# A change to a kernel

A Trainium2 kernel in raw Bass. Each change is traced through the code before it is run; then its result is given, and at the end why.

## The inputs

The reference program's inputs, by name, type and shape:

~~~text
x: float32 [3125, 128]
src: int32 [100000]
dst: int32 [100000]
edge_type_8: int32 [100000]
L0_gnn_ctx: float32 [1, 64]
L0_gnn_W1: float32 [128, 128]
L0_gnn_b1: float32 [128]
L0_gnn_W2: float32 [128, 128]
L0_gnn_b2: float32 [128]
L0_gnn_Wg: float32 [64, 128]
L0_gnn_bg: float32 [128]
L0_gnn_Wb: float32 [64, 128]
L1_gnn_w1: float32 [8, 128, 128]
L1_gnn_sl1: float32 [128, 128]
L1_gnn_b1: float32 [128]
L1_gnn_w2: float32 [8, 128, 128]
L1_gnn_sl2: float32 [128, 128]
L1_gnn_b2: float32 [128]
~~~

## The kernel

This version passes the check below. Parts that the changes do not touch are left out, as marked.

~~~python
import concourse.bass as bass
from concourse import mybir
from contextlib import ExitStack
N_NODES, D, R, CTX = 3125, 128, 8, 64
E = 100000
P = 128
TILES = -(-N_NODES // P)
NP = TILES * P
LAST = N_NODES - (TILES - 1) * P
BATCH = 1024
CH = BATCH // P
NB = -(-E // BATCH)
# ... lines 13 to 15 left out
W = 64
# ... lines 17 to 20 left out
BANK = 512
NBLK = -(-NP // BANK)
PARTS = 3
EARLY_SUMS = 4
BLOCK_ORDER = ((1, 2, 3, 4, NBLK - 1, NBLK - 2, 0), (0, NBLK - 2, *range(1, NBLK - 2), NBLK - 1))
# ... lines 26 to 28 left out
PAIR = 2
# ... lines 30 to 37 left out
HOT_RING = 2
# ... lines 39 to 41 left out
HALF = 32
HCOLS = HALF * R
RSTRIP = 2 * PAIR
# ... lines 45 to 63 stand in the diff
FAST_STAGES, FAST_BANKS = 6, 4
WIN_BANK = 6
# ... lines 66 to 76 left out
assert tuple(g for s in PREP_SETS for g in s) == tuple(range(GROUPS))
# ... lines 78 to 80 left out
class Gathers:
    def __init__(self, first_node):
        self.first_node = first_node
        self.first = (first_node - BACK) // PER_CHUNK + 1
        self.slots = -(-(CHUNKS - self.first) // CH)
        whole = NP - LAST_BLOCK
        self.blocks = [(a, min(a + BANK, whole)) for a in range(first_node, whole, BANK)] + [(whole, NP)]
# ... lines 88 to 101 left out
    def chunks(self, batch):
        first = self.first + CH * batch
        return first, min(CH, CHUNKS - first)
class Made:
    def __init__(self, slots):
        pairs, others = USED // 2, MADE - USED
        self.buffer, self.number, self.made, self.tenant, begin = [0, 1], [0, 1], [2], [None, None], []
        for w in range(pairs):
            begin.append(HSTRIPS * len(self.number))
            own, held = 2 * ((w + 1) % 2), w - 1 if w else None
# ... lines 112 to 118 left out
            if w + 1 < pairs:
                for place in places:
                    self.tenant.append(held if place not in self.buffer[begin[w] // HSTRIPS:] else None)
                    self.buffer.append(place)
# ... lines 123 to 136 stand in the diff
        self.steps = [range(a, b) for a, b in zip(cuts, cuts[1:])] + [range(0)]
        self.quad_slot = [next(s for s, r in enumerate(self.steps) if begin[2 * i + 2] - 1 in r) for i in range(USED // 4)]
# ... lines 139 to 147 left out
def tile_order(gathers, quad_slots):
# ... lines 149 to 151 left out
    at, waiting = {}, sorted(ends)
# ... lines 153 to 155 left out
    return at, [t for _, t in waiting]
def products(slow):
    plan, g, q = [], 0, 0
    for layer in range(4):
# ... lines 160 to 166 left out
                    q += kind == "table"
        plan.append(rows)
# ... lines 169 to 179 stand in the diff
        def sb(name, shape, dt=f32):
            place[name] = nc.sbuf_base
            return stack.enter_context(nc.sbuf_tensor(name, shape, dt))
        def sb_over(name, shape, dt, under, at=0):
            return nc.alloc_sbuf_tensor_at(name, shape, dt, offset=-(-place[under] // 32) * 32 + at)
        def sem(name):
            return stack.enter_context(nc.semaphore(name))
        raw = sb("raw", [P, 8, BATCH])
        raw_cols = raw[:, :, :].rearrange("p a e -> p (a e)")
        dst_i = raw_cols[0:NB, 0:BATCH + 1].bitcast(i32)
        src_i = raw_cols[0:NB, BATCH + 1:2 * BATCH + 1].bitcast(i32)
        rel_i = raw_cols[0:NB, 2 * BATCH + 1:3 * BATCH + 1].bitcast(i32)
        inside, clamped = raw[0:NB, 4, :], raw[0:NB, 5, :]
        parts = raw_cols[:, 0:PARTS * NP // 2].bitcast(bf16).rearrange("p (c t f) -> p c t f", c=PARTS, t=TILES)
        rest = raw[:, 5:7, :].rearrange("p a (h e) -> p (a h) e", h=2)
        chunk_base = raw[:, 7, 0:EDGE_COLS]
        row_sums = sb("row_sums", [NB, 2])
        edge_mem = sb("edges", [P, 2 * EDGE_COLS + NP // 2])
        edges = edge_mem[:, 0:EDGE_ARRAYS * EDGE_COLS].rearrange("p (a b c) -> p a b c", a=EDGE_ARRAYS, c=CH)
        flag_i = sb("flag_i", [1, 1], i32)
# ... lines 200 to 203 left out
        node_id = sb("node_id", [P, NP + W])
        edge_f = node_id[0:NB, 0:EDGE_ARRAYS * BATCH].rearrange("p (a e) -> p a e", a=EDGE_ARRAYS)
        cell_h = sb("cell_h", [P, WIN], f16)
        rel_cols = sb("rel_cols", [P, 2, RSTRIPS], f16)
# ... lines 208 to 218 left out
        xn = sb("xn", [P, TILES, D])
        xT = sb("xT", [P, NP])
        tin = sb("tin", [P, NP])
        acc = sb("acc", [P, NP + W])
# ... lines 223 to 230 left out
        blocks = sb("blocks", [P, 2, TILES * BANK], f16)
        strip_row = blocks[:, 0, 0:STRIPS]
        before = blocks[:, 1, 0:FIRST_COLS * STRIPS].rearrange("p (j s) -> p j s", j=FIRST_COLS)
        blocks_flat = blocks[:, :, :].rearrange("p a b -> p (a b)")
        loop_mem = blocks_flat.bitcast(f32)
# ... lines 236 to 241 left out
        HALF_COLS = TILES * HCOLS
        hot_mem = sb("hot_mem", [P, HALF_COLS], f16)
        PAIR_COLS = 2 * CH * P
        low_hot = hot_mem[:, 0:HOT_RING * PAIR_COLS].rearrange("p (u s n e) -> p u s n e", u=HOT_RING, s=CH, e=2)
        cell_hot = hot_mem[:, HOT_RING * PAIR_COLS:HOT_RING * (PAIR_COLS + 2 * CH * GKEYS)]\
# ... lines 247 to 255 stand in the diff
        row_i = edges[:, ROW, :, :].rearrange("p b c -> p (b c)").bitcast(i32)
        parts2 = [hot_mem[:, c * NP:(c + 1) * NP].bitcast(bf16) for c in range(2)]\
            + [edge_mem[:, 2 * EDGE_COLS:2 * EDGE_COLS + NP // 2].bitcast(bf16)]
        fast_stage = node_id[:, 0:FAST_STAGES * BANK].rearrange("p (s n) -> p s n", s=FAST_STAGES)
        LOW_TILES = (NP // 2 // D, BATCH // D)
        high3_mem = sb_over("high3", [P, TILES, D], f32r, "dinv")
        low3_mem = [sb_over("low3_edges", [P, LOW_TILES[0], D], f32r, "edges", 4 * 2 * EDGE_COLS),
                    sb_over("low3_raw", [P, LOW_TILES[1], D], f32r, "raw", 4 * 7 * BATCH),
                    sb("low3", [P, TILES - sum(LOW_TILES), D], f32r)]
        conv_mem = [sb_over("conv_hots", [P, CONV // 2, 2 * HCOLS], f32r, "hot_mem"),
                    sb_over("conv_raw", [P, CONV // 2, 2 * HCOLS], f32r, "raw", 4 * 8 * HCOLS)]
# ... lines 267 to 272 stand in the diff
        gate = sb("gate", [P, 1])
        shift = sb("shift", [P, 1])
# ... lines 275 to 280 left out
        std = sb("std", [P, TILES])
        rstd = sb("rstd", [P, TILES])
        ps = stack.enter_context(nc.psum_tensor("ps", [P, 8, BANK], f32))
# ... lines 284 to 293 left out
        keys_ready, rel_keys_ready, keys_turned, cols_copied = (
# ... lines 295 to 306 left out
        feat_done, high_ready, rest_ready, mid_ready, low_ready = (
            sem(n) for n in ("feat_done", "high_ready", "rest_ready", "mid_ready", "low_ready"))
# ... lines 309 to 313 left out
        got_rows = [sem(f"got_rows{u}") for u in range(GATHERS)]
        gather_summed, gather_out = sem("gather_summed"), sem("gather_out")
        rhots_ready, rstrip_counted, rstrip_copied = sem("rhots_ready"), sem("rstrip_counted"), sem("rstrip_copied")
        halves_stored = [sem(f"halves_stored{r}") for r in range(RINGS)]
        halves_loaded = [sem(f"halves_loaded{r}") for r in range(RINGS)]
        half_summed, half_copied = sem("half_summed"), sem("half_copied")
# ... lines 320 to 325 stand in the diff
            sem(n) for n in ("sum_ready", "sum_turned", "spread_ready", "group_normed"))
        root_ready = sem("root_ready")
# ... lines 328 to 332 left out
        XG = -(-TILES // 4)
        EDGE_LOADS, W_LOADS = 9, 14
        CTX_BANK, DEG_BANK, KEY_BANK, COUNT_BANK, FAULT_BANK = 4, 4, 6, 7, 5
        TURN_BANK, SPREAD_BANK, FEAT_BANK = 4, 5, 6
        SUM_BANK, QUAD_BANK, ROW_BANK, GATHER_BANK = 4, 5, 6, 7
# ... lines 338 to 351 left out
        def node_tiles(b):
            return range(4 * b, min(4 * b + 4, TILES))
# ... lines 354 to 378 left out
        def blocks_stored(eng):
            for u in range(2):
                eng.wait_ge(counts_stored[u], 16 * len(range(u, NBLK, 2)))
        def fast_tables_stored(eng):
            for s in range(FAST_STAGES):
                eng.wait_ge(stored[s], 16 * len(range(s, 2 * TILES, FAST_STAGES)))
        def tables_stored(eng, slow, layer):
            stores = 1 + max(q for _, kind, _, q in products(slow)[layer] if kind == "table")
            for s in range(STAGES):
                eng.wait_ge(stored[s], 16 * len(range(s, stores, STAGES)))
# ... lines 389 to 391 left out
        slots2, slots3 = gathers[2].slots, gathers[3].slots
        made = Made(slots2)
        sums3, quads3 = spread_sums(slots3)
        tile_at, tiles_left = tile_order(gathers[2], made.quad_slot)
# ... lines 396 to 402 stand in the diff
        first_pair = {2: 0, 3: PAIRS2}
        first_quad = {2: 0, 3: USED // 4}
# ... lines 405 to 433 left out
        def key_events_at(h):
            at = []
            for e, (kind, g) in enumerate(key_events):
# ... lines 437 to 441 left out
                if h == when:
                    at.append(e)
# ... lines 444 to 450 stand in the diff
            return [j for j in range(MADE) if HSTRIPS * j + HSTRIPS - 1 in made.steps[s]]
        def row_step(s):
# ... lines 453 to 459 stand in the diff
        def sums3_done(s):
            return [w for w, _, end in sums3[s] if end == TILES]
        def wide(i):
# ... lines 463 to 471 stand in the diff
            if t < LOW_TILES[0]:
                return low3_mem[0][:, t, :]
            t -= LOW_TILES[0]
# ... lines 475 to 481 stand in the diff
                for r in (2 * (u % 2), 2 * (u % 2) + 1):
                    eng.wait_ge(halves_loaded[r], 16 * (u // 2))
            if i >= CONV:
                eng.wait_ge(tile_summed, i - CONV + 1)
# ... lines 486 to 499 left out
        def split_block(n):
            return n % XG if n < XG else BLOCK_ORDER[n // XG - 1][n % XG]
        def split_features(n):
            b = split_block(n)
            if n >= 2 * XG:
                return xn[:, node_tiles(b)[0]:node_tiles(b)[-1] + 1, :].rearrange("p t f -> p (t f)")
            return ps[:, FEAT_BANK + n % 2 if n < XG else n % XG % 4, 0:block_width(b)]
        def split_parts(n):
            b = split_block(n)
            if n // XG == 1:
                return [part[:, b * BANK:b * BANK + block_width(b)] for part in parts2]
            return parts_of(node_tiles(b))
# ... lines 512 to 521 left out
        def _(sp):
# ... lines 523 to 561 left out
            def store_rows(r):
                for h in range(2):
                    sp.wait_ge(row_second if h else row_first, r + 1)
                    sp.dma_start(table_rows(1, row_order[r], h), stage3[:, (2 * r + h) % STAGES3, :])\
                        .then_inc(stored3[(2 * r + h) % STAGES3], 16)
            def load_pair(p):
                sp.wait_ge(act_wide, (TILES * (p - 1) + 1) // 2)
                sp.wait_ge(dve_wide, TILES * (p - 1) // 2)
                for h in range(2):
                    r = 2 * (p % 2) + h
                    sp.dma_start(halves[r], rcounts_dram[2 * PAIR_ORDER3[p] + h, :, :]).then_inc(halves_loaded[r], 16)
            def relational():
                for s in range(slots2):
                    if s - 1 in tile_at:
                        store_rows(row_number[tile_at[s - 1]])
                    for j in halves_done(s):
                        if made.number[j] // 2 in STAY:
# ... lines 579 to 585 stand in the diff
                    store_rows(row_number[t])
                at = 0
# ... lines 588 to 594 left out
                sp.wait_ge(out_stored, 16 * sum(1 + (TILES - 1 in e[3] and len(e[3]) > 1) for e in finals))
            def store_final(f):
# ... lines 597 to 599 left out
                if whole:
                    sp.dma_start(out[whole[0] * P:(whole[-1] + 1) * P, :].rearrange("(t p) f -> p t f", p=P),
                                 xn[:, whole[0]:whole[-1] + 1, :]).then_inc(out_stored, 16)
# ... lines 603 to 632 left out
        def _(pool):
# ... lines 634 to 670 left out
            def rest_of(slow):
# ... lines 672 to 678 left out
                if not slow:
                    pool.wait_ge(edges_copied, CH)
                    for layer in (2, 3):
# ... lines 682 to 686 left out
                        for n in range(gathers[layer].slots):
# ... lines 688 to 691 left out
                            first, chunks = gathers[layer].chunks(n)
# ... lines 693 to 727 left out
            branch(pool, rest_of)
        @block.scalar
# ... lines 730 to 735 stand in the diff
                if kind == "strips":
# ... lines 737 to 746 stand in the diff
                    act.wait_ge(counts_stored[b % 2], 16 * (b // 2))
                    if b - 2 in BLOCK_ORDER[0][:EARLY_SUMS]:
                        act.wait_ge(block_summed, BLOCK_ORDER[0].index(b - 2) + 1)
# ... lines 750 to 753 left out
            def copy_early(i):
                b = sum_block[i]
                act.wait_ge(block_summed, i + 1)
                nc.scalar.activation(acc[:, b * BANK:(b + 1) * BANK], ps[:, DEG_BANK + i % 2, 0:BANK], ACT.Copy).then_inc(early_copied, 1)
            def copy_x(g):
                n = block_width(g)
                act.wait_ge(x_turned, g + 1)
                nc.scalar.activation(xT[:, g * BANK:g * BANK + n], ps[:, TURN_BANK, 0:n], ACT.Copy).then_inc(x_copied, 1)
            def copy_dinv(g):
                n = block_width(g)
                act.wait_ge(dinv_spread, g + 1)
                nc.scalar.activation(dinv[:, g * BANK:g * BANK + n], ps[:, SPREAD_BANK, 0:n], ACT.Copy).then_inc(dinv_copied, 1)
            def high_part(n):
                if n < 2 * XG:
# ... lines 768 to 774 stand in the diff
            for h in range(PAIRS):
                for e in key_events_at(h):
# ... lines 777 to 797 left out
            def rest_of(slow):
# ... lines 799 to 808 left out
                def turn_counts(k):
                    j, q = k // HSTRIPS, k % HSTRIPS
# ... lines 811 to 821 stand in the diff
                        if q % 2:
                            act.wait_ge(product_done, q + 1)
                            if q >= FAST_STAGES:
                                act.wait_ge(stored[q % FAST_STAGES], 16 * (q // FAST_STAGES))
                            nc.scalar.activation(fast_stage[:, q % FAST_STAGES, :], ps[:, q % FAST_BANKS, :], ACT.Copy).then_inc(act_evac, 1)
                            if 1 <= early_strip(q) <= EARLY_STRIPS:
                                turn_counts(early_strip(q) - 1)
                def gcn_layers():
# ... lines 830 to 832 left out
                    for s in range(XG + 3):
# ... lines 834 to 836 left out
                            copy_table(s - 3)
                        if 1 <= s < XG:
# ... lines 839 to 845 stand in the diff
                            continue
                        act.wait_ge(product_done, g + 1)
                        if kind == "table":
# ... lines 849 to 851 left out
                            nc.scalar.activation(stage[:, q % STAGES, 0:n], ps[:, g % TBANKS, 0:n], ACT.Copy).then_inc(act_evac, 1)
                        else:
                            n = block_width(k)
                            own = acc[:, k * BANK:k * BANK + n]
                            if layer < 2:
                                nc.scalar.activation(own, ps[:, g % TBANKS, 0:n], ACT.Copy).then_inc(act_evac, 1)
# ... lines 858 to 861 left out
                def widen_until(end):
# ... lines 863 to 878 stand in the diff
                    nc.scalar.activation(tin[:, t * QUAD:(t + 1) * QUAD], ps[:, QUAD_BANK, 0:QUAD], ACT.Relu,
# ... lines 880 to 887 left out
                def high_tile(r, bank):
                    act.wait_ge(tile_turned, r + 1)
                    nc.scalar.activation(high3(row_order[r]), ps[:, bank, 0:P], ACT.Copy).then_inc(tile_high, 1)
                def second_rows(r, bank):
                    act.wait_ge(row_product, 2 * r + 2)
                    if 2 * r + 1 >= STAGES3:
                        done, n = row_stored(r, 1)
                        act.wait_ge(done, n)
                    nc.scalar.activation(stage3[:, (2 * r + 1) % STAGES3, :], ps[:, bank, :], ACT.Copy).then_inc(row_second, 1)
                def group_root(f):
# ... lines 898 to 903 stand in the diff
                        if before_ is not None:
                            high_tile(before_, QUAD_BANK)
# ... lines 906 to 911 stand in the diff
                            for q in blocks_done(2, s):
                                end_block(2, q)
                        if before_ is not None and row_step(s) is None:
                            second_rows(before_, ROW_BANK)
                        for q in blocks_done(2, s) if made.steps[s] else ():
# ... lines 917 to 922 stand in the diff
                        second_rows(r, TAIL_BANKS[2 * n + 1])
# ... lines 924 to 959 left out
        def _(pe):
# ... lines 961 to 1068 left out
            def rest_of(slow):
# ... lines 1070 to 1099 left out
                def sum_counts(i):
# ... lines 1101 to 1109 left out
                    first = True
                    for s, own in enumerate(BLOCK_ORDER[0]):
# ... lines 1112 to 1115 left out
                        for t in node_tiles(own):
                            for c in range(PARTS):
                                part = parts2[c][:, t * P:(t + 1) * P] if layer else parts[:, c, t, :]
                                nc.tensor.matmul(total, part, buffer_of(i)[:, t * n:(t + 1) * n], start=first, stop=False)
                                first = False
# ... lines 1121 to 1139 left out
                def count_rstrip(k):
                    if k == 0:
                        pe.wait_ge(block_read, 2 * NBLK)
# ... lines 1143 to 1153 stand in the diff
                    for q, (t, h) in enumerate(fast_rows[p], rows_before(p)):
                        if q >= FAST_BANKS:
# ... lines 1156 to 1186 left out
                def table_products(layer):
                    left = layer_in[layer]
                    pe.wait_ge(tin_ready, layer + 1)
                    for g, kind, k, q in plan[layer]:
# ... lines 1191 to 1201 left out
                        else:
                            t, h = k // 2, k % 2
                            last = nc.tensor.matmul(ps[:, bank, :], left[:, t * P:(t + 1) * P],
# ... lines 1205 to 1221 stand in the diff
                            pe.wait_ge(row_first, TILES)
                            pe.wait_ge(row_second, TILES)
                        if u >= 2:
                            pe.wait_ge(half_copied, PAIRS2 + u - 1)
# ... lines 1226 to 1230 left out
                    nc.tensor.matmul(ps[:, u % 2, 0:2 * HCOLS], low3(t), wide_tile(i), start=False, stop=(k == TILES - 1)).then_inc(tile_summed, 1)
                def add_message(layer, s, i):
                    own = gathers[layer]
# ... lines 1234 to 1282 left out
                def second_row(r):
                    pe.wait_ge(row_first, r + 1)
                    row_products(r, 1, ROW_BANK)
                def relational():
                    for s in range(slots2):
# ... lines 1288 to 1306 left out
                        if s in tile_at:
# ... lines 1308 to 1311 left out
                            if r:
                                pe.wait_ge(tile_low, r)
# ... lines 1314 to 1319 stand in the diff
                    for n, t in enumerate(tiles_left):
                        r = row_number[t]
# ... lines 1322 to 1366 left out
        def _(dve):
# ... lines 1368 to 1465 left out
            def pair_hots(h):
                u, first = h % HOT_RING, 2 * CH * h
# ... lines 1468 to 1471 left out
                for hot, n, a in ((low_hot, P, 0), (cell_hot, GKEYS, 1)):
                    keys = hot_cols[:, a, first:first + 2 * CH].rearrange("p (s e) -> p s e", e=2)
# ... lines 1474 to 1476 left out
            def find_flag():
# ... lines 1478 to 1485 left out
                nc.vector.tensor_tensor(flag_i[:, :], sums[:, 0:1], sums[:, 1:2], ALU.mult).then_inc(mode_ready, 1)
            def scale_x(g):
# ... lines 1488 to 1490 left out
                nc.vector.tensor_tensor(tin[:, at], xT[:, at], dinv[:, at], ALU.mult).then_inc(scaled, 1)
# ... lines 1492 to 1497 stand in the diff
            for h in range(PAIRS):
# ... lines 1499 to 1509 left out
                if h == GATE_AT + 2:
                    dve.wait_ge(gate_ready, 1)
                    nc.vector.scalar_tensor_tensor(out=shift[:, :], in0=cols[:, 1:2], scalar=gate[:, 0:1], in1=ps[:, CTX_BANK, 1:2],
                                                   op0=ALU.mult, op1=ALU.add).then_inc(shift_ready, 1)
# ... lines 1514 to 1528 left out
            def rest_of(slow):
# ... lines 1530 to 1622 left out
                def gcn_layers():
# ... lines 1624 to 1638 left out
                    for s in range(XG + 3):
# ... lines 1640 to 1644 left out
                            copy_table(s - 3)
                        if 1 <= s < XG:
# ... lines 1647 to 1654 stand in the diff
                    then(nc.vector.scalar_tensor_tensor(out=acc[:, cut], in0=acc[:, cut], scalar=SLOPE, in1=acc[:, cut],
                                                        op0=ALU.mult, op1=ALU.max))
# ... lines 1657 to 1662 left out
                if slow:
# ... lines 1664 to 1673 left out
                    nc.vector.tensor_tensor(tin[:, :], xT[:, :], dinv[:, :], ALU.mult).then_inc(tin_ready, 1)
                def table_copies(layer):
                    for g, kind, k, q in plan[layer]:
# ... lines 1677 to 1684 left out
                        else:
                            n = block_width(k)
                            own = acc[:, k * BANK:k * BANK + n]
                            if layer < 2:
                                nc.vector.tensor_copy(own, ps[:, g % TBANKS, 0:n]).then_inc(dve_evac, 1)
                            else:
# ... lines 1691 to 1702 stand in the diff
                    if m >= ONEHOTS:
                        dve.wait_ge(batch_done, m - ONEHOTS + 1)
                    nc.vector.tensor_tensor(nodehot[:, m % ONEHOTS, 0:chunks, :], cell_h[:, 0:WIN].unsqueeze(1).to_broadcast([P, chunks, WIN]),
                                            spread(chunk_of[DST][:, first:first + chunks], WIN), ALU.is_equal).then_inc(node_hots, 1)
# ... lines 1707 to 1711 left out
                    nc.vector.tensor_copy(stage3[:, (2 * r) % STAGES3, :], ps[:, bank, :]).then_inc(row_first, 1)
                def low_tile(r, bank):
# ... lines 1714 to 1725 stand in the diff
                    _, is_block, i, _ = finals[f]
# ... lines 1727 to 1747 left out
                def relational():
                    for k in range(early_strip(2 * TILES), EARLY_STRIPS + HOTS - 1):
                        strip_hots(k)
                    dve.wait_ge(low_ready, 3 * XG)
                    node_onehots(2, 0)
                    for s in range(slots2):
                        if s - 1 in tile_at:
                            first_rows(row_number[tile_at[s - 1]], ROW_BANK)
                        if s - 1 in tile_at:
                            low_tile(row_number[tile_at[s - 1]], QUAD_BANK)
# ... lines 1758 to 1763 stand in the diff
                            copy_sums2(u)
                        if s + 1 < slots2:
# ... lines 1766 to 1834 left out
~~~

## The check

Each version is built for the chip and then run in the instruction-level simulator with its race detector on. The run must end, and the outputs must be finite and agree with the reference within bounds. A version can fail by a data race, a semaphore race, a deadlock, NaN or inf, wrong values, a read of memory that it has not written, or a refusal by the build. The simulator fills memory that was never written with NaN and refuses most reads of bytes that still belong to an earlier tile.

## Change 1, to the kernel above

~~~diff
--- before.py
+++ after.py
@@ -45,19 +45,23 @@
 HSTRIPS = HALF // RSTRIP
 RKEYS = R * TILES
 RCELLS = PAIR * RKEYS
-USED, MADE = 40, 56
+USED, MADE = 44, 56
 LAST_BLOCK = 256
 RGROUPS = -(-MADE * HALF // (PAIR * P))
 RSTRIPS = RGROUPS * P
 REL_TURNS = [range(a, min(a + 4, RGROUPS)) for a in range(0, RGROUPS, 4)]
 PER_CHUNK = 4
 BACK, WIN = 32, 64
-GATHERS, ONEHOTS, HOTS, RINGS = 6, 4, 3, 4
+GATHERS, ONEHOTS, HOTS, RINGS = 6, 4, 4, 4
 AHEAD = 2
 QUAD = 4 * HALF
 STAGES3 = 4
 CONV = 12
 AHEAD_CONV = CONV - 2
+LANE = HCOLS // 2
+ABOVE = 2.0 ** 8
+BELOW = 2.0 ** -1
+WIDE2, LEAD2 = 8, 2
 EARLY_STRIPS, EARLY_FROM = 12, 3
 STAGES = 8
 TBANKS = 6
@@ -123,14 +127,14 @@
                     self.number.append(2 * (w + 1) + place % 2)
                 self.made.append(len(self.number))
         assert len(self.number) == MADE and sorted(self.number) == list(range(MADE))
-        n, gap = TILES * PARTS, 1
+        n, gap = TILES, 1
         begin.append(max(HSTRIPS * MADE, begin[-1] + 2 * HSTRIPS))
         self.pieces = [[] for _ in range(begin[-1])]
         for w in range(pairs):
             own = begin[w + 1] - begin[w] - gap
             for i in range(own):
                 self.pieces[begin[w] + gap + i].append((w, n * i // own, n * (i + 1) // own))
-        cost = [max(5, 2 + sum(b - a for _, a, b in p)) if k >= EARLY_STRIPS else 0 for k, p in enumerate(self.pieces)]
+        cost = [max(10, 4 + 5 * sum(b - a for _, a, b in p)) if k >= EARLY_STRIPS else 0 for k, p in enumerate(self.pieces)]
         until = [sum(cost[:k]) for k in range(len(cost) + 1)]
         steps, slots = len(self.pieces), slots - 1
         cuts = [0] + [next(k for k in range(steps + 1) if until[k] * slots >= until[steps] * min(s + 1, slots)) for s in range(1, slots + 1)]
@@ -169,11 +173,11 @@
     return plan
 def gnn_kernel(nc, x, src, dst, rel, ctx_in, W1, b1, W2, b2, Wg, bg, Wb, w1, sl1, rb1, w2, sl2, rb2, out):
     f32, i32, f16, bf16 = mybir.dt.float32, mybir.dt.int32, mybir.dt.float16, mybir.dt.bfloat16
-    f32r = mybir.dt.float32r
+    f32r, u16, u8 = mybir.dt.float32r, mybir.dt.uint16, mybir.dt.uint8
     ALU, ACT, AX = mybir.AluOpType, mybir.ActivationFunctionType, mybir.AxisListType
     table_gcn = nc.dram_tensor("table_gcn", (NP, D), f32).ap()
     tables_rel = [nc.dram_tensor(f"table_rel{n}", (NP * R, D), f32).ap() for n in range(2)]
-    rcounts_dram = nc.dram_tensor("rcounts", (MADE, P, TILES * HCOLS), f16).ap()
+    rcounts_dram = nc.dram_tensor("rcounts", (MADE, P, TILES * LANE), u16).ap()
     counts_dram = [nc.dram_tensor(f"counts{b}", (P, TILES, block_width(b)), f16).ap() for b in range(NBLK)]
     with ExitStack() as stack:
         place = {}
@@ -247,9 +251,12 @@
             .rearrange("p (u s n e) -> p u s n e", u=HOT_RING, s=CH, e=2)
         rlow_hot = hot_mem[:, 0:HOTS * 2 * P].rearrange("p (u n c) -> p u n c", u=HOTS, c=2)
         rcell_hot = hot_mem[:, HOTS * 2 * P:HOTS * 2 * (P + RCELLS)].rearrange("p (u n c) -> p u n c", u=HOTS, c=2)
-        halves = [blocks_flat[:, r * HALF_COLS:(r + 1) * HALF_COLS] for r in range(RINGS)]
-        half_pairs = [blocks[:, u, :].rearrange("p (h n) -> p h n", h=2) for u in range(2)]
-        nodehot = raw[:, 5:7, :].rearrange("p a (u c w) -> p (a u) c w", u=2, c=CH)
+        HALF_WORDS = TILES * LANE
+        halves = [blocks_flat[:, r * HALF_WORDS:(r + 1) * HALF_WORDS].bitcast(u16) for r in range(RINGS)]
+        half_words = [half.rearrange("p (t w) -> p t w", t=TILES) for half in halves]
+        half_lanes = [blocks_flat[:, 2 * u * HALF_WORDS:2 * (u + 1) * HALF_WORDS].bitcast(u8)
+                      .rearrange("p (h t w l) -> p h t l w", h=2, t=TILES, l=2) for u in range(2)]
+        nodehot = loop_mem[:, RINGS * HALF_WORDS // 2:RINGS * HALF_WORDS // 2 + ONEHOTS * CH * WIN].rearrange("p (u c w) -> p u c w", u=ONEHOTS, c=CH)
         stage3 = xn[:, :, :].rearrange("p t f -> p (t f)")[:, 0:STAGES3 * BANK].rearrange("p (u n) -> p u n", u=STAGES3)
         relsums = {2: xn[:, :, :].rearrange("p t f -> p (t f)")[:, STAGES3 * BANK:STAGES3 * BANK + 4 * HCOLS].rearrange("p (u n) -> p u n", u=4),
                    3: raw_cols[:, 0:8 * HCOLS].rearrange("p (u n) -> p u n", u=8)}
@@ -267,6 +274,9 @@
         got = [m[:, u * CH * D:(u + 1) * CH * D].rearrange("p (c f) -> p c f", c=CH) for m in (node_id, acc) for u in range(3)]
         wg1, wg2, ws1, ws2 = (sb(n, [P, D]) for n in ("wg1", "wg2", "ws1", "ws2"))
         wr1, wr2 = (sb(n, [P, R, D]) for n in ("wr1", "wr2"))
+        high2_mem = sb_over("high2", [P, TILES, D], f32r, "raw")
+        low2_mem = sb_over("low2", [P, TILES, D], f32r, "raw", 4 * TILES * D)
+        wide2_mem = sb_over("wide2", [P, WIDE2, 2 * HCOLS], f32r, "blocks", 2 * RINGS * HALF_WORDS + 4 * ONEHOTS * CH * WIN)
         wgate, wbias = (sb(n, [CTX, D]) for n in ("wgate", "wbias"))
         cols = sb("cols", [P, 5])
         ctx_c = sb("ctx_c", [CTX, 1])
@@ -320,6 +330,7 @@
         quad_summed, quad_out = sem("quad_summed"), sem("quad_out")
         tile_turned, tile_high, tile_low = (sem(n) for n in ("tile_turned", "tile_high", "tile_low"))
         act_wide, dve_wide, tile_summed = sem("act_wide"), sem("dve_wide"), sem("tile_summed")
+        act_wide2, dve_wide2 = sem("act_wide2"), sem("dve_wide2")
         row_product, row_first, row_second = sem("row_product"), sem("row_first"), sem("row_second")
         stored3 = [sem(f"stored3_{u}") for u in range(STAGES3)]
         sum_ready, sum_turned, spread_ready, group_normed = (
@@ -396,7 +407,7 @@
         row_order = [t for _, t in sorted(tile_at.items())] + tiles_left
         row_number = {t: r for r, t in enumerate(row_order)}
         TAIL_BANKS = (2, 3, ROW_BANK, 1)
-        assert len(tiles_left) == 2 and slots2 - 1 not in tile_at
+        assert len(tiles_left) == 2
         first_batch = {2: 0, 3: slots2}
         first_block = {2: 0, 3: len(gathers[2].blocks)}
         PAIRS2 = USED // 2
@@ -444,7 +455,7 @@
             return at
         assert KEYS_TURNED[3] + len(PREP_SETS[3]) // 2 <= RELS_TURNED < TURN_AT and FLAG_AT < TURN_AT
         def strip_bank(k):
-            return DEG_BANK if k < EARLY_STRIPS else 2 * (k % 2)
+            return DEG_BANK + k % 2 if k < EARLY_STRIPS else k % 4
         def strip_pair(k):
             return made.number[k // HSTRIPS] * (HALF // PAIR) + 2 * (k % HSTRIPS)
         def halves_done(s):
@@ -453,7 +464,7 @@
             steps = made.steps[s]
             return steps[(len(steps) - 1) // 2] if steps and s - 1 in tile_at else None
         def sums_done(pieces):
-            return [w for w, _, end in pieces if end == TILES * PARTS]
+            return [w for w, _, end in pieces if end == TILES]
         steps_until = [TILES + sum(b - a for t in range(s) for _, a, b in sums3[t]) for s in range(slots3 + 1)]
         STEPS3 = TILES * (MADE // 2)
         assert steps_until[-1] == STEPS3
@@ -463,9 +474,28 @@
             return (dve_wide if i % 2 else act_wide), i // 2 + 1
         def wide_tile(i):
             return conv_mem[i % CONV // (CONV // 2)][:, i % (CONV // 2), :]
+        def in_lanes(tile):
+            return tile.rearrange("p (h l w) -> p h l w", h=2, l=2)
         def narrow_tile(i):
-            u, t = i // TILES, row_order[i % TILES]
-            return half_pairs[u % 2][:, :, t * HCOLS:(t + 1) * HCOLS]
+            return half_lanes[i // TILES % 2][:, :, row_order[i % TILES], :, :]
+        def by_dve2(i):
+            return i % 3 == 2
+        def wide2(i):
+            return (dve_wide2, i // 3 + 1) if by_dve2(i) else (act_wide2, i // 3 * 2 + i % 3 + 1)
+        def wide_tile2(i):
+            return wide2_mem[:, i % WIDE2, :]
+        def narrow_tile2(i):
+            return half_lanes[i // TILES % 2][:, :, i % TILES, :, :]
+        def wait_to_widen2(eng, i):
+            eng.wait_ge(rstrip_copied, HSTRIPS * made.made[i // TILES])
+            if i >= WIDE2:
+                eng.wait_ge(half_summed, i - WIDE2 + 1)
+        def tiles_until(k):
+            return sum(b - a for pieces in made.pieces[:k + 1] for _, a, b in pieces)
+        def high2(t):
+            return high2_mem[:, t, :]
+        def low2(t):
+            return low2_mem[:, t, :]
         def high3(t):
             return high3_mem[:, t, :]
         def low3(t):
@@ -475,7 +505,7 @@
             return low3_mem[1][:, t, :] if t < LOW_TILES[1] else low3_mem[2][:, t - LOW_TILES[1], :]
         def wait_to_widen(eng, i, first):
             if first:
-                eng.wait_ge(half_summed, PAIRS2)
+                eng.wait_ge(half_summed, TILES * PAIRS2)
                 eng.wait_ge(rstrip_copied, MADE * HSTRIPS)
             u = i // TILES
             if u >= 2 and (i % TILES) < 2:
@@ -579,7 +609,9 @@
                             continue
                         sp.wait_ge(rstrip_copied, HSTRIPS * (j + 1))
                         sp.dma_start(rcounts_dram[made.number[j], :, :], halves[made.buffer[j]]).then_inc(halves_stored[made.buffer[j]], 16)
-                sp.wait_ge(half_summed, PAIRS2)
+                if slots2 - 1 in tile_at:
+                    store_rows(row_number[tile_at[slots2 - 1]])
+                sp.wait_ge(half_summed, TILES * PAIRS2)
                 for r in range(RINGS):
                     sp.wait_ge(halves_stored[r], 16 * (made.buffer.count(r) - 1))
                 for t in tiles_left:
@@ -730,6 +762,10 @@
         def _(act):
             act.wait_ge(patterns_ready, 5)
             nc.scalar.activation(warm[:, :], strip_node[:, 0:1], ACT.Copy)
+            def in_halves(strips):
+                return strips.rearrange("p (j l q) -> p j q l", l=2, q=HSTRIPS)
+            def lane_keys(a, first, end):
+                return rel_cols[:, a, first * P:end * P].rearrange("p (j q l) -> p j q l", l=2, q=HSTRIPS)
             def copy_columns(e):
                 kind, n = key_events[e]
                 act.wait_ge(keys_turned, e + 1)
@@ -737,10 +773,10 @@
                     keys = ps[:, KEY_BANK, 0:2 * P].rearrange("p (a s) -> p a s", a=2)
                     nc.scalar.activation(hot_cols[:, :, n * P:(n + 1) * P], keys, ACT.Copy).then_inc(cols_copied, 1)
                     if n < RGROUPS:
-                        nc.scalar.activation(rel_cols[:, 0, n * P:(n + 1) * P], keys[:, 0, :], ACT.Copy).then_inc(cols_copied, 1)
+                        nc.scalar.activation(lane_keys(0, n, n + 1), in_halves(keys[:, 0, :]), ACT.Copy).then_inc(cols_copied, 1)
                 else:
                     own = REL_TURNS[n]
-                    nc.scalar.activation(rel_cols[:, 1, own[0] * P:(own[-1] + 1) * P], ps[:, KEY_BANK, 0:len(own) * P], ACT.Copy).then_inc(cols_copied, 1)
+                    nc.scalar.activation(lane_keys(1, own[0], own[-1] + 1), in_halves(ps[:, KEY_BANK, 0:len(own) * P]), ACT.Copy).then_inc(cols_copied, 1)
             def evacuate_units(h):
                 b, at = 2 * h // UNIT_BLOCK, 2 * h % UNIT_BLOCK * PAIR * CH
                 if b >= 2 and at == 0:
@@ -768,7 +804,11 @@
                     act.wait_ge(feat_done, n + 1)
                 else:
                     act.wait_ge(normed, normed_until[n % XG])
-                nc.scalar.activation(split_parts(n)[0], split_features(n), ACT.Copy).then_inc(high_ready, 1)
+                if n < 2 * XG:
+                    nc.scalar.activation(split_parts(n)[0], split_features(n), ACT.Copy).then_inc(high_ready, 1)
+                else:
+                    own = node_tiles(split_block(n))
+                    nc.scalar.activation(high2_mem[:, own[0]:own[-1] + 1, :], xn[:, own[0]:own[-1] + 1, :], ACT.Copy).then_inc(high_ready, 1)
             def mid_part(n):
                 act.wait_ge(rest_ready, n + 1)
                 nc.scalar.activation(split_parts(n)[1], split_rest(n), ACT.Copy).then_inc(mid_ready, 1)
@@ -811,11 +851,10 @@
                     if q == 0 and made.stores(j):
                         act.wait_ge(halves_stored[made.buffer[j]], 16 * made.stores(j))
                         if made.tenant[j] is not None:
-                            act.wait_ge(half_summed, made.tenant[j] + 1)
+                            act.wait_ge(half_summed, TILES * (made.tenant[j] + 1))
                     act.wait_ge(rstrip_counted, k + 1)
-                    to = halves[made.buffer[j]].rearrange("p (t m) -> p t m", t=TILES)[:, :, q * RSTRIP * R:(q + 1) * RSTRIP * R]
-                    nc.scalar.activation(to.rearrange("p t (b m) -> p t b m", b=2),
-                                         ps[:, strip_bank(k):strip_bank(k) + 2, 0:RCELLS].rearrange("p b (m t) -> p t b m", t=TILES), ACT.Copy)\
+                    to = half_words[made.buffer[j]][:, :, q * PAIR * R:(q + 1) * PAIR * R]
+                    nc.scalar.activation(to, ps[:, strip_bank(k), 0:RCELLS].rearrange("p (m t) -> p t m", t=TILES), ACT.Copy, scale=ABOVE)\
                         .then_inc(rstrip_copied, 1)
                 def copy_table(p):
                     for q in range(rows_before(p), rows_before(p + 1)):
@@ -839,7 +878,6 @@
                             deviation(s - 1)
                         if 2 <= s <= XG + 1:
                             high_part(2 * XG + s - 2)
-                            mid_part(2 * XG + s - 2)
                 def table_copies(layer):
                     for g, kind, k, q in plan[layer]:
                         if g % 2 == 0:
@@ -863,16 +901,19 @@
                     for i in range(widened[0], min(end, STEPS3)):
                         if i % 2 == 0:
                             wait_to_widen(act, i, i == 0)
-                            nc.scalar.activation(wide_tile(i).rearrange("p (h n) -> p h n", h=2), narrow_tile(i), ACT.Copy).then_inc(act_wide, 1)
+                            nc.scalar.activation(in_lanes(wide_tile(i)), narrow_tile(i), ACT.Copy).then_inc(act_wide, 1)
                     widened[0] = max(widened[0], end)
                 def copy_sums3(u):
                     act.wait_ge(tile_summed, TILES * (u + 1))
                     if u >= 4:
                         act.wait_ge(quad_summed, first_quad[3] + (u - 4) // 2 + 1)
                     at = SUM_SLOTS3[u] if u < 4 else 2 * (u % 4)
-                    nc.scalar.activation(relsums[3][:, at:at + 2, :].rearrange("p h (r d) -> p h d r", r=R),
-                                         ps[:, u % 2, 0:2 * HCOLS].rearrange("p (h d r) -> p h d r", h=2, r=R), ACT.Copy)\
-                        .then_inc(half_copied, 1)
+                    for l in range(2):
+                        own = slice(l * HALF // 2, (l + 1) * HALF // 2)
+                        last = nc.scalar.activation(relsums[3][:, at:at + 2, :].rearrange("p h (r d) -> p h d r", r=R)[:, :, own, :],
+                                                    ps[:, u % 2, 0:2 * HCOLS].rearrange("p (h d r) -> p h d r", h=2, r=R)[:, :, own, :],
+                                                    ACT.Copy, scale=1.0 if l else BELOW)
+                    last.then_inc(half_copied, 1)
                 def end_quad(layer, i):
                     act.wait_ge(quad_summed, first_quad[layer] + i + 1)
                     t = quad_tile(layer, i)
@@ -898,6 +939,11 @@
                     tiles = slice(finals[f][3][0], finals[f][3][-1] + 1)
                     act.wait_ge(spread_ready, f + 1)
                     nc.scalar.activation(std[:, tiles], mv[:, tiles, 1], ACT.Sqrt, bias=eps[:, 0:1]).then_inc(root_ready, 1)
+                def widen2(k):
+                    for i in range(tiles_until(k - 1), tiles_until(k)):
+                        if not by_dve2(i):
+                            wait_to_widen2(act, i)
+                            nc.scalar.activation(in_lanes(wide_tile2(i)), narrow_tile2(i), ACT.Copy).then_inc(act_wide2, 1)
                 def relational():
                     for s in range(slots2):
                         before_ = row_number[tile_at[s - 1]] if s - 1 in tile_at else None
@@ -906,6 +952,7 @@
                         for k in made.steps[s]:
                             if EARLY_STRIPS <= k < MADE * HSTRIPS:
                                 turn_counts(k)
+                            widen2(k + LEAD2)
                             if before_ is not None and k == row_step(s):
                                 second_rows(before_, ROW_BANK)
                         if not made.steps[s]:
@@ -917,6 +964,9 @@
                             end_block(2, q)
                         for i in quads_done(2, s):
                             end_quad(2, i)
+                    if slots2 - 1 in tile_at:
+                        high_tile(row_number[tile_at[slots2 - 1]], QUAD_BANK)
+                        second_rows(row_number[tile_at[slots2 - 1]], ROW_BANK)
                     for n, t in enumerate(tiles_left):
                         r = row_number[t]
                         high_tile(r, 4 + r % 2)
@@ -1143,11 +1193,11 @@
                     elif k <= EARLY_STRIPS:
                         pe.wait_ge(rstrip_copied, k)
                     else:
-                        pe.wait_ge(rstrip_copied, k - 1)
+                        pe.wait_ge(rstrip_copied, k - 3)
                     pe.wait_ge(rhots_ready, k + 1)
-                    for c in range(2):
-                        last = nc.tensor.matmul(ps[:, strip_bank(k) + c, 0:RCELLS], rlow_hot[:, k % HOTS, :, c], rcell_hot[:, k % HOTS, :, c],
-                                                start=True, stop=True)
+                    for c, dt in enumerate((bf16, f16)):
+                        last = nc.tensor.matmul(ps[:, strip_bank(k), 0:RCELLS], rlow_hot.bitcast(dt)[:, k % HOTS, :, c],
+                                                rcell_hot[:, k % HOTS, :, c], start=(c == 0), stop=(c == 1))
                     last.then_inc(rstrip_counted, 1)
                 def find_table(p):
                     pe.wait_ge(xT_copied, p + 1)
@@ -1205,17 +1255,15 @@
                                                     layer_w[layer][:, 4 * h:4 * h + 4, :].rearrange("p r f -> p (r f)"),
                                                     start=True, stop=True)
                         last.then_inc(product_done, 1)
-                def sum_product(u, k):
-                    if k == 0:
+                def sum_product(u, t):
+                    if t == 0:
                         pe.wait_ge(low_ready, 3 * XG)
-                        pe.wait_ge(rstrip_copied, HSTRIPS * made.made[u])
                         if u:
                             pe.wait_ge(half_copied, u)
-                    t, c = k // PARTS, k % PARTS
-                    last = nc.tensor.matmul(ps[:, SUM_BANK, 0:2 * HCOLS], parts[:, c, t, :], half_pairs[u % 2][:, :, t * HCOLS:(t + 1) * HCOLS],
-                                            start=(k == 0), stop=(k == TILES * PARTS - 1))
-                    if k == TILES * PARTS - 1:
-                        last.then_inc(half_summed, 1)
+                    i, total = u * TILES + t, ps[:, SUM_BANK, 0:2 * HCOLS]
+                    pe.wait_ge(*wide2(i))
+                    nc.tensor.matmul(total, high2(t), wide_tile2(i), start=(t == 0), stop=False)
+                    nc.tensor.matmul(total, low2(t), wide_tile2(i), start=False, stop=(t == TILES - 1)).then_inc(half_summed, 1)
                 def sum_tile(u, k):
                     if k == 0:
                         if u == 1:
@@ -1314,6 +1362,8 @@
                                 pe.wait_ge(row_second, r)
                             turn_tile(r, QUAD_BANK)
                             row_products(r, 0, ROW_BANK)
+                    if slots2 - 1 in tile_at:
+                        second_row(row_number[tile_at[slots2 - 1]])
                     pe.wait_ge(half_copied, PAIRS2)
                     pe.wait_ge(quad_out, USED // 4)
                     pe.wait_ge(tile_low, TILES - 2)
@@ -1492,6 +1542,11 @@
             def rest_part_of(n):
                 dve.wait_ge(high_ready, n + 1)
                 nc.vector.tensor_tensor(split_rest(n), split_features(n), split_parts(n)[0], ALU.subtract).then_inc(rest_ready, 1)
+            def low_features(p):
+                dve.wait_ge(high_ready, 2 * XG + p + 1)
+                own = node_tiles(BLOCK_ORDER[1][p])
+                at = slice(own[0], own[-1] + 1)
+                nc.vector.tensor_tensor(low2_mem[:, at, :], xn[:, at, :], high2_mem[:, at, :].bitcast(f32), ALU.subtract).then_inc(low_ready, 1)
             def low_part_of(n):
                 dve.wait_ge(mid_ready, n + 1)
                 nc.vector.tensor_tensor(split_parts(n)[2], split_rest(n), split_parts(n)[1], ALU.subtract).then_inc(low_ready, 1)
@@ -1647,8 +1702,7 @@
                             norm_group(s - 1)
                         if 2 <= s <= XG + 1:
                             copy_group_back(s - 2)
-                            rest_part_of(2 * XG + s - 2)
-                            low_part_of(2 * XG + s - 2)
+                            low_features(s - 2)
                 def first_layer_end(sums_, cut):
                     then(nc.vector.tensor_tensor(acc[:, cut], sums_, dinv[:, cut], ALU.mult))
                     then(nc.vector.tensor_scalar(acc[:, cut], acc[:, cut], cols[:, 0:1], None, ALU.add))
@@ -1691,12 +1745,18 @@
                                 nc.vector.tensor_scalar(own, ps[:, g % TBANKS, 0:n], cols[:, 1 + layer:2 + layer], None,
                                                         ALU.add).then_inc(dve_evac, 1)
                 def copy_sums2(u):
-                    dve.wait_ge(half_summed, u + 1)
+                    dve.wait_ge(half_summed, TILES * (u + 1))
                     if u >= 2:
                         dve.wait_ge(quad_summed, (u - 2) // 2 + 1)
                     at = 2 * (u % 2)
-                    nc.vector.tensor_copy(relsums[2][:, at:at + 2, :].rearrange("p h (r d) -> p h d r", r=R),
-                                          ps[:, SUM_BANK, 0:2 * HCOLS].rearrange("p (h d r) -> p h d r", h=2, r=R)).then_inc(half_copied, 1)
+                    for l in range(2):
+                        own = slice(l * HALF // 2, (l + 1) * HALF // 2)
+                        to = relsums[2][:, at:at + 2, :].rearrange("p h (r d) -> p h d r", r=R)[:, :, own, :]
+                        sums_ = ps[:, SUM_BANK, 0:2 * HCOLS].rearrange("p (h d r) -> p h d r", h=2, r=R)[:, :, own, :]
+                        if l:
+                            nc.vector.tensor_copy(to, sums_).then_inc(half_copied, 1)
+                        else:
+                            nc.vector.tensor_scalar(to, sums_, BELOW, None, ALU.mult)
                 def node_onehots(layer, n):
                     m = first_batch[layer] + n
                     first, chunks = gathers[layer].chunks(n)
@@ -1714,12 +1774,17 @@
                     t = row_order[r]
                     dve.wait_ge(tile_high, r + 1)
                     nc.vector.tensor_tensor(low3(t), ps[:, bank, 0:P], high3(t).bitcast(f32), ALU.subtract).then_inc(tile_low, 1)
+                def widen2(k):
+                    for i in range(tiles_until(k - 1), tiles_until(k)):
+                        if by_dve2(i):
+                            wait_to_widen2(dve, i)
+                            nc.vector.tensor_copy(in_lanes(wide_tile2(i)), narrow_tile2(i)).then_inc(dve_wide2, 1)
                 widened = [0]
                 def widen_until(end):
                     for i in range(widened[0], min(end, STEPS3)):
                         if i % 2:
                             wait_to_widen(dve, i, i == 1)
-                            nc.vector.tensor_copy(wide_tile(i).rearrange("p (h n) -> p h n", h=2), narrow_tile(i)).then_inc(dve_wide, 1)
+                            nc.vector.tensor_copy(in_lanes(wide_tile(i)), narrow_tile(i)).then_inc(dve_wide, 1)
                     widened[0] = max(widened[0], end)
                 def add_input(f):
                     at = slice(finals[f][3][0] * P, (finals[f][3][-1] + 1) * P)
@@ -1758,6 +1823,7 @@
                         for k in made.steps[s]:
                             if EARLY_STRIPS <= k and k + HOTS - 1 < MADE * HSTRIPS:
                                 strip_hots(k + HOTS - 1)
+                            widen2(k + LEAD2)
                             for u in sums_done(made.pieces[k - 1]) if k > made.steps[s][0] else ():
                                 copy_sums2(u)
                         for u in sums_done(made.pieces[made.steps[s][-1]]) if made.steps[s] else ():
~~~

### Trace

1. Hunks in order.
   - Constants: USED 40→44, HOTS 3→4; new LANE=128, ABOVE, BELOW, WIDE2=8, LEAD2=2.
   - Made: pieces count TILES instead of TILES*PARTS; new costs.
   - dtypes u16 and u8; `rcounts_dram` becomes u16 of TILES*LANE.
   - `halves` narrow within `blocks`, `half_words` and `half_lanes` replace `half_pairs`, and `nodehot` moves from `raw` into `blocks`.
   - `high2`, `low2` over `raw`; `wide2` over `blocks`.
   - Semaphores `act_wide2`, `dve_wide2`.
   - The assert on `slots2 - 1 not in tile_at` goes.
   - `strip_bank`, `sums_done`, lane helpers, half_summed thresholds.
   - SP: a store for slot slots2-1.
   - ACT: lane keys, `high_part`, `turn_counts`, widening, `copy_sums3`, a tail for slot slots2-1.
   - PE: `count_rstrip`, `sum_product`, a tail `second_row`.
   - DVE: `low_features`, `copy_sums2`, `widen2`.

2. Space in `blocks`. HALF_WORDS = 25*128 = 3200. Four halves take 12800 words = 25600 bytes. `nodehot` takes 4*8*64 fp32 = 8192 bytes, up to 33792. `wide2` starts at 2*4*3200+8192 = 33792 and takes 8*512*4 = 16384, ending at 50176. `blocks` holds 2*25*512*2 = 51200 bytes. It fits, with no overlap.

3. Space in `raw`, 32768 bytes. `high2` is 0..12800 and `low2` 12800..25600. `rest` starts at 20480, so is it still live? `low_part_of` waits on `mid_ready` after ACT's read, and `low_features` comes behind DVE's wait on `block_summed` in `end_sum(NBLK)`, which PE raises only after waiting on `low_ready` for all of these parts. `low3_raw` starts at 28672. `conv_raw` and the layer 3 sums wait, through `wait_to_widen`, for half_summed 25*22 = 550. No live overlap appears.

4. Does the byte packing give right counts? `rlow_hot.bitcast(bf16)` reads fp16 1.0, 0x3C00, as 2^-7; the second product reads it as 1. After `scale=ABOVE` the word is 2*n0 + 256*n1: low byte 2*n0, high byte n1. Lane 0 is later multiplied by BELOW = 0.5. `in_halves` puts strip (j,l,q) at (j,q,l), so c equals l, and lane l covers destinations 16l..16l+15, matching `own`. Two accumulating matmuls write 400 columns of one bank, `start` on the first only; the Trainium skill's PSUM page gives overwrite, then add. The values are consistent for ordinary cell counts.

5. Strip banks. Late strips use k%4 and, after strip 12, wait rstrip_copied ≥ k-3; from strip 16 on, strip k-4 held that bank and its copy brings the count to k-3, and for strips 12 to 15 PE's waits on `evacuated` have freed banks 0 to 3. Early strips wait for k. HOTS=4 needs 4*2*(128+400) = 4224 of the 6400 columns of `hot_mem`. Closed.

6. Can widening lock up? For pair w, pieces start at begin[w]+1, so `widen2(k+2)` reaches them at k = begin[w]-1, just after `turn_counts(k)`. The wait is rstrip_copied ≥ 8*made[w] = begin[w], met by that strip. First: w=0, begin 16, k=15, count 16. With own=15 a piece holds at most two tiles. Widening tile i needs half_summed i-7, at piece k-2 or earlier. DVE's copy at k=begin[w+1] comes after `widen2(begin+2)`, whose tile index 3 of the new pair needs only 25(w+1)-4 sums. There is no cycle. The per-engine numbering for i=0,1,2,3 is ACT 1, ACT 2, DVE 1, ACT 3; the last, i=549, is ACT 367.

7. Features. `low_ready` gets 14 from the earlier parts and 7 from `low_features`, hence 3*XG=21. `low_features` waits on high_ready, so PE's wait on 21 covers both `high2` and `low2`.

8. `copy_sums2` writes two halves and increments on the second only. The TensorE page calls DVE strict FIFO, and PE's next pair waits on half_copied. ACT does the same in `copy_sums3`. The PSUM operand is one per instruction and each output is SBUF fp32.

9. Slot slots2-1: who serves its tile? SP, ACT and PE each gain `if slots2 - 1 in tile_at:`. PE runs `second_row`, whose first line is `pe.wait_ge(row_first, r + 1)`. `row_first` is incremented in `first_rows` on DVE. In DVE's `relational` the call is `if s - 1 in tile_at: first_rows(...)` with s in range(slots2), so it reaches at most slot slots2-2. `low_tile` has the same condition. No DVE hunk adds a call after the loop, and the old assert made such a call pointless. Lines 1766 on are left out and unchanged.

10. Is that slot used? Taking CHUNKS as about 782, first = (1408-32)//4+1 = 345, so slots2 = ceil(437/8) = 55. Blocks are now 1408..1920..2432..2944 and 2944..3200. The last chunk whose window touches node 2943 is 743, batch (743-345)//8 = 49; four tiles come free there together. The cut with min(s+1, slots) leaves the last ranges empty, so quad 10 ends in slot 52. If a tile goes in the slot after it becomes ready, the four take 50..53 and quad 10's takes 54 = slots2-1. With same-slot placement it ends at 53. The body of `tile_order` is left out. In the old layout a last partial block of one tile left room, and its assert held. The dropped assert and three new tails agree with slot 54 being used.

11. If used: PE stops at row_first, DVE has either gone on to `tiles_left`, where `first_rows` needs row_product from PE, or waits elsewhere on PE. ACT's `second_rows` waits row_product 2r+2, which PE never issues. PE's next `tile_low, TILES - 2` = 23 would also miss one. SP waits too.

12. Weighing: packing, buffers, widening and banks close by steps 2 to 8. The remaining fault is the last-slot tile, for which DVE has no printed producer of row_first and tile_low. It is certain on every schedule once slots2-1 is in `tile_at`, which the dropped assert makes likely though the placement lines are unseen. The forecast is a hang at PE's wait on row_first.

Verdict before the run: it deadlocks (chance of passing: 40 in 100).

### Result

The version passed the check. It also gave the right result on a Trainium2 chip.

## Why change 1 passed

A near version was refused by the build:

~~~text
AssertionError: ran out of SBUF while allocating tensor std (dt.float32[128, 25]); need 100B, have 88B (base=229256, top=229344)
  line 1914, in kernel: gnn_kernel(nc, *[args[n] for n in _INS], out)
  line 297, in gnn_kernel: std = sb("std", [P, TILES])
  line 186, in sb: return stack.enter_context(nc.sbuf_tensor(name, shape, dt))
~~~

From that version to this one (the hunks that bear on the fault; 13 others are left out):

~~~diff
--- before.py
+++ after.py
@@ -253,8 +252,10 @@
         rlow_hot = hot_mem[:, 0:HOTS * 2 * P].rearrange("p (u n c) -> p u n c", u=HOTS, c=2)
         rcell_hot = hot_mem[:, HOTS * 2 * P:HOTS * 2 * (P + RCELLS)].rearrange("p (u n c) -> p u n c", u=HOTS, c=2)
-        halves = [blocks_flat[:, r * HALF_COLS:(r + 1) * HALF_COLS] for r in range(RINGS)]
-        half_words = [half.bitcast(i32).rearrange("p (t w) -> p t w", t=TILES) for half in halves]
-        half_lanes = [blocks[:, u, :].bitcast(u16).rearrange("p (h t w l) -> p h t l w", h=2, t=TILES, l=2) for u in range(2)]
-        nodehot = raw_cols[:, HIGH_WORDS + LOW_WORDS:7 * BATCH].rearrange("p (u c w) -> p u c w", u=ONEHOTS, c=CH)
+        HALF_WORDS = TILES * LANE
+        halves = [blocks_flat[:, r * HALF_WORDS:(r + 1) * HALF_WORDS].bitcast(u16) for r in range(RINGS)]
+        half_words = [half.rearrange("p (t w) -> p t w", t=TILES) for half in halves]
+        half_lanes = [blocks_flat[:, 2 * u * HALF_WORDS:2 * (u + 1) * HALF_WORDS].bitcast(u8)
+                      .rearrange("p (h t w l) -> p h t l w", h=2, t=TILES, l=2) for u in range(2)]
+        nodehot = loop_mem[:, RINGS * HALF_WORDS // 2:RINGS * HALF_WORDS // 2 + ONEHOTS * CH * WIN].rearrange("p (u c w) -> p u c w", u=ONEHOTS, c=CH)
         stage3 = xn[:, :, :].rearrange("p t f -> p (t f)")[:, 0:STAGES3 * BANK].rearrange("p (u n) -> p u n", u=STAGES3)
         relsums = {2: xn[:, :, :].rearrange("p t f -> p (t f)")[:, STAGES3 * BANK:STAGES3 * BANK + 4 * HCOLS].rearrange("p (u n) -> p u n", u=4),
@@ -269,14 +270,4 @@
                     sb_over("low3_raw", [P, LOW_TILES[1], D], f32r, "raw", 4 * 7 * BATCH),
                     sb("low3", [P, TILES - sum(LOW_TILES), D], f32r)]
-        high2_mem = sb_over("high2", [P, TILES, D], f32r, "raw")
-        HOTS_END = 2 * HOTS * 2 * (P + RCELLS)
-        low2_mem = [sb_over("low2_raw", [P, LOW_WORDS // D, D], f32r, "raw", 4 * HIGH_WORDS),
-                    sb_over("low2_node_id", [P, 1, D], f32r, "node_id", 4 * (NP + W - D)),
-                    sb_over("low2_acc", [P, 1, D], f32r, "acc", 4 * (NP + W - D)),
-                    sb("low2", [P, 3, D], f32r),
-                    sb_over("low2_xn", [P, 1, D], f32r, "xn", 4 * (TILES - 1) * D)]
-        low2_place = {**{t: (0, t) for t in range(16)}, **{20 + n: (0, 16 + n) for n in range(3)}, 23: (1, 0), 16: (2, 0),
-                      **{17 + n: (3, n) for n in range(3)}, TILES - 1: (4, 0)}
-        wide2_mem = [sb_over("wide2_hots", [P, 3, 2 * HCOLS], f32r, "hot_mem", HOTS_END), sb("wide2", [P, WIDE2 - 3, 2 * HCOLS], f32r)]
         conv_mem = [sb_over("conv_hots", [P, CONV // 2, 2 * HCOLS], f32r, "hot_mem"),
                     sb_over("conv_raw", [P, CONV // 2, 2 * HCOLS], f32r, "raw", 4 * 8 * HCOLS)]
@@ -284,4 +275,7 @@
         wg1, wg2, ws1, ws2 = (sb(n, [P, D]) for n in ("wg1", "wg2", "ws1", "ws2"))
         wr1, wr2 = (sb(n, [P, R, D]) for n in ("wr1", "wr2"))
+        high2_mem = sb_over("high2", [P, TILES, D], f32r, "raw")
+        low2_mem = sb_over("low2", [P, TILES, D], f32r, "raw", 4 * TILES * D)
+        wide2_mem = sb_over("wide2", [P, WIDE2, 2 * HCOLS], f32r, "blocks", 2 * RINGS * HALF_WORDS + 4 * ONEHOTS * CH * WIN)
         wgate, wbias = (sb(n, [CTX, D]) for n in ("wgate", "wbias"))
         cols = sb("cols", [P, 5])
~~~

The change brings in three large tiles for layer 2, and SBUF had too little room for the part of them that the near version allocated afresh. It holds because `high2_mem`, `low2_mem` and `wide2_mem` are all `sb_over` views. Change 1 adds no `sb(` call.

The near version did add two: `sb("low2", [P, 3, D], f32r)`, 1536 bytes, and `sb("wide2", [P, WIDE2 - 3, 2 * HCOLS], f32r)`, 2048 bytes for each tile beyond three, with that version's `WIDE2` not printed. Those bytes per partition went ahead of `std`, and its message says 100B needed, 88B left. The rule, from the message, is that each fresh tile must fit under `top`.

The room came from narrowing the counts. The near version's four halves of `HALF_COLS` fp16 words took 4 * 12800 = 51200 bytes, all of `blocks`. With `HALF_WORDS = TILES * LANE` and byte lanes they take 25600, so `nodehot` (8192 bytes) and `wide2` (16384) follow, ending at 50176. With `nodehot` out of `raw`, `high2` and `low2` end at 25600 of 32768.

Reuse is ordered too: `dve.wait_ge(low_ready, 3 * XG)` precedes the first `node_onehots`, and `wait_to_widen2` holds `wide2` writes for `rstrip_copied` and `half_summed`. The chip run was right as well.

The trace in hindsight. Steps 11 and 12 went wrong; what step 9 reads from the printed DVE lines is true, but it does not cover the lines left out. The printed guard `if slots2 - 1 in tile_at:` does nothing when that slot holds no tile, and step 10 itself left both placements open. It rested on `first_node` 1408, which is not printed, and then read the dropped assert and the new guards as agreement that the slot is used. A removed assert only permits a case.

Step 11's hang is conditional on that membership and on no DVE call serving the tile; neither was shown. Step 12 then called the hang certain once the slot is used, although DVE lines from 1766 on are not printed. The pass shows that the combination does not occur; which half fails, no printed line tells.

Steps 2 and 3 did the deciding sums correctly, but did not state that no new `sb(` allocation is made. Step 2 also left out the order against older contents of `blocks`.

Step 6 has a small slip: with own=15, `widen2(begin+2)` ends at tile index 2 of the pair, since 25*2//15 = 3. The requirement is then 25(w+1)-5 sums, so its conclusion stands.

To carry over. When a change adds large tiles to a nearly full SBUF, separate fresh `sb` allocations from `sb_over` views, then check each view's byte range and the waits that end the old contents. A branch guarded by an unproven membership is a possibility, not a finding.
